# A change to a kernel

A Trainium2 kernel in raw Bass. Each change is traced through the code before it is run; then its result is given, and at the end why.

## The inputs

The reference program's inputs, by name, type and shape:

~~~text
x: float32 [8, 256, 128]
ctx_1024: float32 [8, 64, 128]
mask_BxS2_bk0: bool [8, 64]
L0_xattn_Wq: float32 [128, 128]
L0_xattn_bq: float32 [128]
L0_xattn_Wk: float32 [128, 128]
L0_xattn_bk: float32 [128]
L0_xattn_Wv: float32 [128, 128]
L0_xattn_bv: float32 [128]
L0_xattn_Wo: float32 [128, 128]
L0_xattn_bo: float32 [128]
L0_ffn_gate_w: float32 [128, 8]
L0_ffn_c_fc: float32 [8, 128, 512]
L0_ffn_fc_bias: float32 [8, 1, 512]
L0_ffn_c_proj: float32 [8, 512, 128]
L0_ffn_proj_bias: float32 [8, 1, 128]
L1_xattn_Wq: float32 [1024, 128]
L1_xattn_bq: float32 [1024]
L1_xattn_Wk: float32 [1024, 128]
L1_xattn_bk: float32 [1024]
L1_xattn_Wv: float32 [1024, 128]
L1_xattn_bv: float32 [1024]
L1_xattn_Wo: float32 [128, 1024]
L1_xattn_bo: float32 [128]
L1_ffn_Wq: float32 [128, 128]
L1_ffn_Wk: float32 [128, 128]
L1_ffn_Wv: float32 [128, 128]
L1_ffn_Wo: float32 [128, 128]
L1_ffn_bo: float32 [128]
L1_ffn_Wr: float32 [128, 8]
L1_ffn_We1: float32 [8, 128, 512]
L1_ffn_be1: float32 [8, 512]
L1_ffn_We2: float32 [8, 512, 128]
L1_ffn_be2: float32 [8, 128]
L1_ffn_ln1_g: float32 [128]
L1_ffn_ln1_b: float32 [128]
L1_ffn_ln2_g: float32 [128]
L1_ffn_ln2_b: float32 [128]
L2_xattn_Wq: float32 [128, 128]
L2_xattn_bq: float32 [128]
L2_xattn_Wkv: float32 [128, 256]
L2_xattn_bkv: float32 [256]
L2_xattn_Wout: float32 [128, 128]
L2_xattn_bout: float32 [128]
L2_ffn_gate_w: float32 [8, 128]
L2_ffn_ln_w: float32 [128]
L2_ffn_ln_b: float32 [128]
L2_ffn_fc1s: float32 [8, 512, 128]
L2_ffn_b1s: float32 [8, 512]
L2_ffn_fc2s: float32 [8, 128, 512]
L2_ffn_b2s: float32 [8, 128]
L3_xattn_fm_w: float32 [8, 8]
L3_xattn_fm_b: float32 [8]
L3_xattn_fc_w: float32 [128, 256]
L3_xattn_fc_b: float32 [128]
L3_ffn_weight: float32 [128, 128]
L3_ffn_alpha: float32 [1]
L3_ffn_bias: float32 [128]
~~~

## The kernel

This version passes the check below. Parts that the changes do not touch are left out, as marked.

~~~python
from contextlib import ExitStack
import numpy as np
import concourse.bass as bass
from concourse import mybir
F32 = mybir.dt.float32
F32R = mybir.dt.float32r
I32 = mybir.dt.int32
BF16 = mybir.dt.bfloat16
ALU = mybir.AluOpType
ACT = mybir.ActivationFunctionType
X_AXIS = mybir.AxisListType.X
B, TQ, D = 8, 256, 128
N = B * TQ
NT = N // 128
TK = 64
H, HD = 16, 8
C = H // 2
HD1 = 64
E, F = 8, 512
# ... lines 20 to 22 left out
def wait(eng, sem, value):
    if isinstance(value, int) and value <= 0:
        return
    eng.wait_ge(sem, value)
# ... lines 27 to 94 left out
def build(nc, t):
    cols = packs()
    with ExitStack() as ctx:
        def sb(name, shape, dt=F32):
            return ctx.enter_context(nc.sbuf_tensor(name, shape, dt))
        def sem(name):
            return ctx.enter_context(nc.semaphore(name))
        ps = ctx.enter_context(nc.psum_tensor("ps", [128, 8, 512], F32))
        cw = sb("cw", [128, cols.width])
        x = sb("x", [128, NT, D])
        xn = sb("xn", [128, NT, D])
# ... lines 106 to 119 left out
        xs = sb("xs", [128, 2, 2, D])
# ... lines 121 to 133 left out
        class AttnSignals:
            def __init__(self):
# ... lines 136 to 145 left out
                self.raw_done = sem("attn_raw_done")
# ... lines 147 to 159 left out
                self.y_done = sem("attn_y_done")
        class MoeSignals:
            def __init__(self):
                self.logits = sem("moe_logits")
# ... lines 164 to 169 left out
        class RowSignals:
            def __init__(self):
# ... lines 172 to 184 left out
                self.y_done = sem("row_y_done")
# ... lines 186 to 188 left out
        class ChoiceSignals:
            def __init__(self):
# ... lines 191 to 198 left out
                self.biased = sem("choice_biased")
                self.added = [sem("choice_added0"), sem("choice_added1")]
                self.back = [sem(f"choice_back{k}") for k in range(4)]
        class WideSignals:
            def __init__(self):
# ... lines 204 to 228 left out
                self.y_done = sem("wide_y_done")
        class SelfSignals:
            def __init__(self):
                self.ones = sem("self_ones")
                self.qk_raw = sem("self_qk_raw")
                self.raw_done = sem("self_raw_done")
# ... lines 235 to 250 left out
                self.y_done = sem("self_y_done")
# ... lines 252 to 264 left out
        rstd_done, xn_done, xT_raw = sem("ln_rstd_done"), sem("ln_xn_done"), sem("ln_xT_raw")
        ln_xT_done, ln_x_done, ln_saved = sem("ln_xT_done"), sem("ln_x_done"), sem("ln_saved")
        ln_scaled, ln_shift = sem("ln_scaled"), sem("ln_shift")
        shift = sb("shift", [128, 2, 2])
        class Norm:
# ... lines 270 to 281 left out
            def dve_stats(self, v, b, u):
                v.wait_ge(in_x, 16)
                wait(v, rstd_done, self.n0 + b)
                v.sem_inc(passed, 1)
                made = [marked(v.bn_stats(stats[:, u, k, :], self.tile(2 * b + k))) for k in range(2)]
                for k in range(2):
                    v.wait_ge(chain, made[k])
                    v.sem_inc(passed, 1)
                    v.bn_aggr(mv[:, u, k, :], stats[:, u, k, :]).then_inc(aggr_done, 1)
            def pool_rstd(self, g, b, u):
                g.wait_ge(aggr_done, 2 * (self.n0 + b) + 2)
                g.sem_inc(passed_pool, 1)
                g.tensor_scalar(rstd[:, u, :], mv[:, u, :, 1], self.eps, None, ALU.add).then_inc(eps_done, 1)
                g.wait_ge(eps_done, self.n0 + b + 1)
                g.tensor_tensor(rstd[:, u, :], rstd[:, u, :], K("minus_half"), ALU.pow).then_inc(rstd_done, 1)
            def pool_shift(self, g, b, u):
                g.wait_ge(rstd_done, self.n0 + b + 1)
                g.tensor_tensor(shift[:, u, :], mv[:, u, :, 0], rstd[:, u, :], ALU.mult).then_inc(ln_shift, 1)
                g.wait_ge(ln_shift, 2 * (self.f0 + b) + 1)
                g.tensor_scalar(shift[:, u, :], shift[:, u, :], -1.0, None, ALU.mult).then_inc(ln_shift, 1)
            def act_apply(self, a, b, u):
                wait(a, xT_raw, self.n0 + b)
                a.wait_ge(ln_shift, 2 * (self.f0 + b) + 2)
                for k in range(2):
                    ins = a.activation(xs[:, u, k, :], self.tile(2 * b + k), ACT.Identity, bias=shift[:, u, k:k + 1], scale=rstd[:, u, k:k + 1])
                ins.then_inc(xn_done, 1)
            def dve_apply(self, v, b, u):
                wait(v, xT_raw, self.n0 + b)
                v.wait_ge(rstd_done, self.n0 + b + 1)
                for k in range(2):
                    ins = v.scalar_tensor_tensor(xs[:, u, k, :], self.tile(2 * b + k), mv[:, u, k, 0:1],
                                                 rstd[:, u, k:k + 1].to_broadcast([128, D]), ALU.subtract, ALU.mult)
                if self.affine is None:
                    ins.then_inc(xn_done, 1)
                    return
                ins.then_inc(ln_scaled, 1)
                g, c = (K(n).unsqueeze(1).to_broadcast([128, 2, D]) for n in self.affine)
                v.wait_ge(ln_scaled, 2 * (self.a0 + b) + 1)
                v.tensor_tensor(xs[:, u, :, :], xs[:, u, :, :], g, ALU.mult).then_inc(ln_scaled, 1)
                v.wait_ge(ln_scaled, 2 * (self.a0 + b) + 2)
                out = xs[:, u, :, :] if self.rows is None else self.rows[:, bass.ds(2 * b, 2), :]
                v.tensor_tensor(out, xs[:, u, :, :], c, ALU.add).then_inc(xn_done, 1)
            def pe_transpose(self, p, b, u, bank):
                p.wait_ge(xn_done, self.n0 + b + 1)
                for k in range(2):
                    ins = p.transpose(bank[:, 128 * k:128 * k + 128], xs[:, u, k, :], ident)
                ins.then_inc(xT_raw, 1)
            def act_xT(self, a, b, u, bank):
                a.wait_ge(xT_raw, self.n0 + b + 1)
                a.activation(xnT[:, bass.ds(b * TQ, TQ)], bank, ACT.Copy).then_inc(ln_xT_done, 1)
            def pool_save(self, g, b, u):
                g.wait_ge(xn_done, self.n0 + b + 1)
                g.tensor_copy(self.keep[:, bass.ds(2 * b, 2), :], xs[:, u, :, :]).then_inc(ln_saved, 1)
        class PreSignals:
            def __init__(self):
                self.aggr_done = sem("pre_aggr_done")
                self.rstd_done = sem("pre_rstd_done")
                self.xn_done = sem("pre_xn_done")
                self.xT_raw = sem("pre_xT_raw")
# ... lines 341 to 347 stand in the diff
            def __init__(self, order, after=(), landed=None, more=None):
                self.n0, self.s, self.after, self.landed, self.more = B * order, pre_signals, after, landed, more
            def dve_stats(self, v, b):
                s, u = self.s, b % 2
                if b == 0:
                    for sm, value in self.after:
                        v.wait_ge(sm, value)
                if self.landed is not None:
                    sm, value = self.landed[b]
                    v.wait_ge(sm, value)
# ... lines 358 to 364 stand in the diff
                    v.wait_ge(chain, made[k])
                    v.sem_inc(passed, 1)
                    v.bn_aggr(pre_mv[:, u, k, :], pre_stats[:, u, k, :]).then_inc(s.aggr_done, 1)
            def pool_rstd(self, g, b):
# ... lines 369 to 384 stand in the diff
                p.wait_ge(s.xn_done, self.n0 + b + 1)
                for k in range(2):
                    ins = p.transpose(PRE_XT[:, 128 * k:128 * k + 128], pre_xs[:, b % 2, k, :], ident)
                ins.then_inc(s.xT_raw, 1)
            def act_xT(self, a, b):
                s = self.s
                a.wait_ge(s.xT_raw, self.n0 + b + 1)
                a.activation(xnT[:, TQ * b:TQ * b + TQ], PRE_XT, ACT.Copy).then_inc(s.xT_done, 1)
# ... lines 393 to 396 left out
        keys_r = sb("keys_r", [128, H, TQ], F32R)
        queries_r = sb("queries_r", [128, 2, 2, 4, TQ], F32R)
# ... lines 399 to 404 left out
        class XAttn:
            def __init__(self, layer, order, pre, ln, pe_after=(), sync_after=None, pool_after=()):
                self.pe_after, self.pool_after = pe_after, pool_after
                self.sync_after = pe_after if sync_after is None else sync_after
                parts = 2 if layer == 3 else 1
                self.L, self.parts, self.pre, self.ln = layer, parts, pre, ln
                self.n0 = B * order
                self.m0, self.q0 = B * order, order
# ... lines 413 to 444 left out
            def act_prepare(self, a):
                s, P = self.s, self.parts
                for part in range(P):
                    if part > 0:
                        a.wait_ge(s.k_split, self.q0 + part)
                    for t_ in range(4):
# ... lines 451 to 454 left out
                        elif part == 0:
                            ins = a.activation(dst, ps[:, 2 + t_, :], ACT.Exp, bias=K("fmb"))
                        else:
                            ins = a.activation(dst, ps[:, 2 + t_, :], ACT.Exp, bias=nfmb[:, 0:1], scale=-1.0)
                    ins.then_inc(s.k_done, 1)
                if P == 2:
                    a.wait_ge(s.v_raw, self.q0 + 1)
                    a.wait_ge(s.v_zero, self.q0 + 1)
                    for j in range(2):
                        for b0 in (0, 4):
                            for sg in range(2):
                                ins = a.activation(self.v_place(j, b0, sg), self.v_raw(j, b0), ACT.Exp, scale=1.0 - 2.0 * sg)
# ... lines 467 to 486 left out
                    ins.then_inc(s.v_done, 1)
            def pool_prepare(self, g):
                for sm, value in self.pool_after:
# ... lines 490 to 496 stand in the diff
                p.wait_ge(s.v_done, self.q0 + 1)
                p.wait_ge(s.k_split, self.q0 + P)
                def body(i, u, has):
                    w = 1 - u
                    if has(1):
                        b = i - 1
                        n = self.n0 + b
                        p.wait_ge(s.q_split, self.m0 + b + 1)
                        p.wait_ge(s.kb_done, self.m0 + P * b + P)
                        wait(p, s.mT_done, n)
                        wait(p, s.on_done, 2 * (self.m0 + b - 1))
# ... lines 508 to 517 left out
                    for r in range(2):
                        if has(0):
                            wait(p, s.raw_done, 2 * (self.m0 + i) + r)
                            if r == 0:
                                wait(p, ln_x_done, self.ln.r0 + i - 2)
                                p.wait_ge(self.pre.s.xT_done, self.pre.n0 + i + 1)
# ... lines 524 to 527 left out
                        if has(2) and r < P:
                            b = i - 2
                            if r == 0:
                                p.wait_ge(s.p_done, 2 * (self.n0 + b) + 2)
                                wait(p, s.on_done, 2 * (self.m0 + b))
                            wait(p, s.acc_out, self.m0 + P * b + r)
# ... lines 534 to 543 left out
                    if has(2):
                        b = i - 2
                        p.wait_ge(s.acc_out, self.m0 + P * b + P)
                        for k in range(2):
# ... lines 548 to 562 stand in the diff
                            if g == 0:
                                p.wait_ge(s.mT_done, n + 1)
                            wait(p, s.p_done, 2 * n - 1 + g)
                            for c in range(4 * g, 4 * g + 4):
# ... lines 567 to 570 left out
                                ins = p.matmul(out, sel_r[:, c, :], nmaxT[:, w, :], start=False, stop=True)
                            ins.then_inc(s.s_done, 1)
                        if has(2) and g == 0:
                            p.wait_ge(s.on_done, 2 * (self.m0 + b) + 2)
# ... lines 575 to 582 stand in the diff
                            wait(p, s.oT_done, self.m0 + P * b + g)
                            for k in range(2):
                                ins = p.transpose(ps[:, 7, 128 * k:128 * k + 128], on[:, k, g, :], ident)
                            ins.then_inc(s.oT_raw, 1)
                    if has(2):
                        p.wait_ge(s.oT_done, self.m0 + P * b + P)
# ... lines 589 to 593 left out
                        ins.then_inc(s.y_done, 1)
                self.rounds(body)
            def act(self, a):
                s, P = self.s, self.parts
                def body(i, u, has):
                    w = 1 - u
                    for r in range(2):
                        if has(0):
                            if r == 0:
                                wait(a, s.q_split, self.m0 + i)
                            a.wait_ge(s.q_raw, 2 * (self.m0 + i) + r + 1)
                            if P == 1:
                                for k in range(2):
                                    ins = a.activation(q_raw[:, 512 * r + 256 * k:512 * r + 256 * k + 256], ps[:, 7, 256 * k:256 * k + 256],
                                                       ACT.Identity, bias=K(f"bq{self.L}")[:, 2 * r + k:2 * r + k + 1])
                            else:
                                a.activation(q_raw[:, 512 * r:512 * r + 512], ps[:, 7, :], ACT.Exp, bias=K("fmb"))
                                ins = a.activation(q_raw[:, 1024 + 512 * r:1536 + 512 * r], ps[:, 7, :], ACT.Exp, bias=nfmb[:, 0:1], scale=-1.0)
                            ins.then_inc(s.raw_done, 1)
                        if has(2) and r < P:
                            b = i - 2
                            if r == 0:
                                wait(a, s.o_done, 2 * (self.m0 + b))
                            a.wait_ge(s.pv_done, self.m0 + P * b + r + 1)
                            a.activation(acc[:, 512 * r:512 * r + 512], ps[:, 6, :], ACT.Copy).then_inc(s.acc_out, 1)
                    if has(1):
                        n = self.n0 + i - 1
                        a.wait_ge(s.mT_raw, n + 1)
# ... lines 622 to 629 stand in the diff
                            wait(a, s.pv_done, self.m0 + P * (i - 2))
                            a.activation(pT[:, w, 4 * g:4 * g + 4, :].rearrange("p c q -> p (c q)"),
                                         S4[g].rearrange("p a n -> p (a n)"), ACT.Exp, scale=self.scale).then_inc(s.p_done, 1)
                        if has(2) and g < P:
# ... lines 634 to 639 stand in the diff
                def body(i, u, has):
                    w = 1 - u
                    if has(1):
                        n = self.n0 + i - 1
                        for k in range(2):
# ... lines 645 to 654 stand in the diff
                        wait(v, s.q_split, m)
                        upper_made = marked(v.tensor_scalar(q_upper[:, 0:1024 * P].bitcast(I32), q_raw[:, 0:1024 * P].bitcast(I32), -4096,
                                                            K("split_sign")[:, 0:1].bitcast(I32), ALU.bitwise_and, ALU.bitwise_xor))
                    if has(2):
                        b = i - 2
                        m = self.m0 + b
                        for k in range(2):
                            v.wait_ge(s.o_done, 2 * m + k + 1)
                            wait(v, s.oT_raw, self.m0 + P * b)
# ... lines 664 to 666 left out
                            for part in range(P):
                                ins = v.tensor_tensor(
                                    on[:, k, part, :].rearrange("p (c j d) -> p c j d", c=C, j=2),
                                    o[:, :, 0:16 * P].rearrange("p c (j s d) -> p c j s d", j=2, s=P)[:, :, :, part, :],
                                    sums.unsqueeze(3).to_broadcast([128, C, 2, HD]), ALU.mult)
# ... lines 672 to 676 left out
                                               K("split_all")[:, 0:1], q_upper[:, 0:1024 * P], ALU.mult, ALU.add).then_inc(s.q_split, 1)
                    if has(2):
                        v.wait_ge(s.y_done, self.n0 + b + 1)
                        tiles = x[:, bass.ds(2 * b, 2), :]
# ... lines 681 to 688 stand in the diff
                def body(i, u, has):
                    if has(0):
                        if isinstance(i, int) and i == 0:
                            g.wait_ge(s.k_split, self.q0 + P)
                            g.wait_ge(s.v_done, self.q0 + 1)
                        wait(g, s.s_done, 2 * (self.n0 + i) - 2)
                        for part in range(P):
# ... lines 696 to 707 stand in the diff
        identr = sb("identr", [128, 128], F32R)
        identr_done = sem("identr_done")
        beta_dram = nc.dram_tensor("beta_rows", (B, C, 128), F32).ap()
# ... lines 711 to 723 left out
        small = sb("small", [128, 32])
        owner_f, owner = sb("owner_f", [1, 2 * N // 128 + E]), sb("owner", [1, 2 * N // 128 + E], I32)
        pos_back = sb("pos_back", [128, 2 * NT], I32)
# ... lines 727 to 730 left out
        rc = {n: sb(f"rc_{n}", [128, NT]) for n in ("m1", "m2", "idx", "e2", "den", "p1", "p2")}
        thr = sb("thr", [128, 1], I32)
        step4, cand4 = sb("step4", [128, 4], I32), sb("cand4", [128, 4], I32)
        cnt = sb("cnt", [128, 2])
        cnt3 = sb("cnt3", [128, 3], BF16)
        same_bf = sb("same_bf", [128, 128], BF16)
        idx = sb("idx", [128, 2 * N // 128 + E], I32)
# ... lines 738 to 742 left out
        class Moe:
# ... lines 744 to 747 left out
            def pe_logits(self, p):
                p.wait_ge(ln_xT_done, self.before.t0 + B)
                for t_ in range(NT):
                    ins = p.matmul(ps[:, 0, E * t_:E * t_ + E], xnT[:, 128 * t_:128 * t_ + 128], K(f"gate{self.L}"), start=True, stop=True)
                ins.then_inc(self.s.logits, 1)
# ... lines 753 to 756 left out
            def probs(self, v):
                s = self.s
                after = lambda ins: v.wait_ge(s.chain, self.link(ins))
                v.wait_ge(s.logits, self.L + 1)
                lg = tiles8(ps[:, 0, 0:128])
                after(v.tensor_reduce(rc["m1"][:, :], lg, X_AXIS, ALU.max))
                v.tensor_tensor(rt["val"][:, :, :], lg, bc(rc["m1"]), ALU.subtract).then_inc(s.logits_read, 1)
                v.wait_ge(s.exp_out, self.r0 + 1)
# ... lines 765 to 768 left out
            def act_probs(self, a):
                a.wait_ge(self.s.logits_read, self.r0 + 1)
                a.activation(rt["tmp"][:, :, :], rt["val"][:, :, :], ACT.Exp).then_inc(self.s.exp_out, 1)
            def top2(self, v):
# ... lines 773 to 784 left out
                v.tensor_tensor(rc["p2"][:, :], rc["m2"][:, :], rc["m1"][:, :], ALU.subtract).then_inc(s.logits_read, 1)
            def dve_logits(self, v):
                v.wait_ge(self.s.logits, self.L + 1)
# ... lines 788 to 790 left out
            def act_pair(self, a, n):
                a.wait_ge(self.s.logits_read, self.r0 + n)
                a.activation(rc["e2"][:, :], rc["p2"][:, :], ACT.Exp).then_inc(self.s.exp_out, 1)
            def pair_probs(self, v, n):
                after = lambda ins: v.wait_ge(self.s.chain, self.link(ins))
                v.wait_ge(self.s.exp_out, self.r0 + n)
# ... lines 797 to 828 left out
        BLOCKS = [E * CAP0 // 128, 2 * N // 128 + E]
        row_signals = RowSignals()
# ... lines 831 to 837 left out
        class Experts:
# ... lines 839 to 849 left out
            def dve_positions(self, v):
# ... lines 851 to 894 left out
                for q in range(4):
                    at = 8 * q
                    v.tensor_tensor(lane[:, at:at + 8, :], pos_lo[:, at:at + 8].unsqueeze(2).to_broadcast([128, 8, 128]),
                                    K("iota").bitcast(I32).unsqueeze(1).to_broadcast([128, 8, 128]), ALU.is_equal).then_inc(self.s.lanes_done, 1)
# ... lines 899 to 907 left out
            def sync_rows(self, sp):
                rows = self.rows.rearrange("(t p) n -> p t n", p=128)
                for b in range(B):
                    sp.wait_ge(ln_saved, self.norm.k0 + b + 1)
                    sp.dma_start(rows[:, 2 * b:2 * b + 2, :], self.norm.keep[:, 2 * b:2 * b + 2, :]).then_inc(self.s.rows_out, 16)
            def sync_first(self, sp):
                sp.wait_ge(self.moe.s.logits, self.L + 1)
# ... lines 915 to 920 left out
            def sync(self, sp):
                s, per = self.s, CAP0 // 128
                results = self.results.rearrange("(b p) n -> p b n", p=128)
                for b in range(self.n):
                    sp.wait_ge(s.y_done, self.n0 + b + 1)
# ... lines 926 to 954 left out
            def pe_transpose(self, p, b):
                s = self.s
                slot, count = self.ring(b)
                p.wait_ge(s.row_in[slot], count)
                if b >= 2:
                    p.wait_ge(s.t_done, self.n0 + b - 1)
                p.transpose(ps[:, b % 2, 0:128], tok_x[:, slot, :], ident).then_inc(s.t_raw, 1)
# ... lines 962 to 977 left out
            def pe_fc2(self, p, b):
# ... lines 979 to 983 left out
                if b >= 2:
                    p.wait_ge(s.y_done, self.n0 + b - 1)
# ... lines 986 to 1002 left out
            def act(self, a):
                s = self.s
                for b in range(self.n):
# ... lines 1006 to 1008 left out
                    for c in range(FC):
                        ins = a.activation(tok_h[:, b % 2, c, :], ps[:, 2 + b % 2, 128 * c:128 * c + 128], self.gelu,
                                           bias=self.slot(b).bias1[:, c:c + 1])
# ... lines 1012 to 1018 left out
            def dve_pick(self, v, b):
                s = self.s
                if b >= 3:
                    v.wait_ge(s.y_done, self.n0 + b - 2)
# ... lines 1023 to 1040 left out
            def dve_result(self, v, b):
# ... lines 1042 to 1047 left out
                v.tensor_tensor(tok_y[:, b % 4, :], ps[:, 4 + b % 2, 0:128], self.slot(b).bias2, ALU.add).then_inc(s.y_done, 1)
# ... lines 1049 to 1056 left out
        class Choice:
# ... lines 1058 to 1071 left out
            def sync_first(self, sp):
                sp.wait_ge(self.moe.logits, 3)
                for e in range(6):
                    self.sync_weights(sp, e)
            def sync_zeros(self, sp):
                s = self.s
                sp.wait_ge(s.base_done, 1)
                sp.dma_start(sums1_dram.rearrange("(t p) n -> p t n", p=128), xn[:, :, :]).then_inc(s.sums_out, 16)
            def pool_zeros(self, g):
                g.memset(xn[:, :, :], 0.0).then_inc(self.s.base_done, 1)
            def sync_rows(self, sp):
# ... lines 1083 to 1087 left out
                for b in range(B):
                    sp.wait_ge(xn_done, self.inner.n0 + b + 1)
# ... lines 1090 to 1093 left out
            def sync_rest(self, sp):
                s = self.s
                sums = sums_dram.rearrange("(t p) n -> p t n", p=128)
                for e in range(6, E):
                    sp.wait_ge(self.r.fc2_done, self.n0 + e - 5)
                    sp.wait_ge(s.biased, e - 5)
# ... lines 1100 to 1103 left out
                for k in range(4):
                    sp.dma_start(x[:, 4 * k:4 * k + 4, :], sums[:, 4 * k:4 * k + 4, :]).then_inc(s.back[k], 16)
                    sp.dma_start(xn[:, 4 * k:4 * k + 4, :], sums1[:, 4 * k:4 * k + 4, :]).then_inc(s.back[k], 16)
# ... lines 1107 to 1149 left out
            def dve_lists(self, v):
# ... lines 1151 to 1165 left out
                v.tensor_tensor(pairs(oh_hi), rank_hi.unsqueeze(2).to_broadcast([128, NT * E, 16]), iota, ALU.is_equal).then_inc(s.routed, 1)
# ... lines 1167 to 1170 left out
                v.tensor_tensor(slot_rows.rearrange("p (a b) -> p a b", a=8), slot_list.unsqueeze(1).to_broadcast([128, 8, 16]),
                                K("slot_low").unsqueeze(2).to_broadcast([128, 8, 16]), ALU.mult).then_inc(s.routed, 1)
# ... lines 1173 to 1215 left out
            def pe_transpose(self, p, e):
                s, u = self.r, e % 2
                p.wait_ge(s.row_in[e % 4], 4 * self.n0 + 32 * (e // 4) + 32)
                if e >= 2:
                    p.wait_ge(s.t_done, self.n0 + e - 1)
                for h in range(2):
                    ins = p.transpose(ps[:, u, 128 * h:128 * h + 128], xg[:, e, h, 0:D], ident)
                ins.then_inc(s.t_raw, 1)
# ... lines 1224 to 1253 left out
            def act(self, a):
                s = self.r
                for e in range(E):
# ... lines 1257 to 1259 left out
                    for c in range(FC):
                        a.wait_ge(s.fc1_done, self.n0 + FC * e + 2 * (c // 2) + 2)
                        a.activation(hg[:, u, c, :], ps[:, 2 + 2 * u + c // 2, 256 * (c % 2):256 * (c % 2) + 256], ACT.Gelu_apprx_tanh,
                                     bias=self.slots[e % 6].bias1[:, c:c + 1]).then_inc(s.gelu_done, 1)
# ... lines 1264 to 1351 left out
        keep = on[:, :, :, :].rearrange("p k a d -> p (k a d)")
# ... lines 1353 to 1361 left out
        class Wide:
# ... lines 1363 to 1400 left out
            def act_prepare(self, a):
                s = self.s
                a.wait_ge(s.zero, 1)
                for c in range(C):
# ... lines 1405 to 1407 left out
                    for kind in range(2):
                        bias = K("bk1" if kind == 0 else "bv1")
# ... lines 1410 to 1417 left out
            def dve_prepare(self, v):
                s = self.s
                for k in range(4):
                    v.wait_ge(row_signals.y_out[k], 16 * BLOCKS[0] // 4)
# ... lines 1422 to 1453 left out
                v.tensor_tensor(beta_parts[:, 1, :], beta_flat, beta_parts[:, 0, :], ALU.subtract).then_inc(s.part_done, 1)
# ... lines 1455 to 1474 left out
            def pe(self, p):
# ... lines 1476 to 1478 left out
                def body(t):
                    if t < 2 * B:
                        b, k = t // 2, t % 2
                        p.wait_ge(ln_xT_done, self.before.t0 + b + 1)
# ... lines 1483 to 1491 left out
                    if t >= 7 and t % 2 == 1:
                        b = (t - 7) // 2
                        p.wait_ge(ln_x_done, self.ln.r0 + b + 1)
# ... lines 1495 to 1503 left out
                    if 0 <= t - 3 < 2 * B:
# ... lines 1505 to 1507 left out
                        if k == 0 and b >= 2:
                            p.wait_ge(ln_x_done, self.ln.r0 + b - 1)
                            p.wait_ge(ln_xT_done, self.ln.t0 + b - 1)
                        for c in range(C):
                            ins = p.matmul(ps[:, b % 2, 128 * k:128 * k + 128], by_key[:, n % 2, c, :], VW[:, b, c, :], start=(c == 0), stop=(c == C - 1))
                        ins.then_inc(s.y_done, 1)
                self.units(body)
            def act(self, a):
                s = self.s
                def body(t):
# ... lines 1518 to 1526 left out
                    if 0 <= t - 2 < 2 * B:
                        n = t - 2
                        a.wait_ge(s.pt_raw, n + 1)
                        if n >= 2:
                            a.wait_ge(s.y_done, n - 1)
# ... lines 1532 to 1534 left out
            def dve(self, v):
                s = self.s
                heads = lambda ap: ap.rearrange("p (h k) -> p h k", k=TK)
                def body(t):
                    if t < 2 * B:
# ... lines 1540 to 1545 left out
                        v.tensor_tensor(heads(weighed[t % 3]), banks, nmax[:, u, 0, 0:H].unsqueeze(2).to_broadcast([128, H, TK]),
                                        ALU.subtract).then_inc(s.sub_done, 1)
# ... lines 1548 to 1555 left out
                    if t >= 5 and t % 2 == 1 and (t - 5) // 2 < B:
                        b = (t - 5) // 2
                        v.wait_ge(s.y_done, 2 * b + 2)
                        tiles = x[:, 2 * b:2 * b + 2, :]
                        v.tensor_tensor(tiles, tiles, ps[:, b % 2, 0:256].rearrange("p (a d) -> p a d", a=2), ALU.add).then_inc(ln_x_done, 1)
                        v.wait_ge(ln_x_done, self.ln.r0 + b + 1)
                        self.ln.dve_stats(v, b, b % 2)
                self.units(body)
            def pool(self, g):
                s = self.s
                def body(t):
# ... lines 1567 to 1577 left out
                    if 0 <= t - 1 < 2 * B:
# ... lines 1579 to 1581 left out
                        g.tensor_tensor(probs, probs, rsum[:, n % 2, :].unsqueeze(2).to_broadcast([128, H, TK]), ALU.mult).then_inc(s.pn_done, 1)
# ... lines 1583 to 1600 left out
        class SelfAttn:
# ... lines 1602 to 1608 left out
            def pe(self, p):
# ... lines 1610 to 1644 left out
                def project(b, r):
                    if r == 0:
                        p.wait_ge(ln_xT_done, self.before.t0 + b + 1)
                    wait(p, s.raw_done, 4 * b + r)
# ... lines 1649 to 1657 left out
                def body(i, is_in):
                    o, b, n = i - 3, i - 2, i - 1
                    for g in range(NG):
# ... lines 1661 to 1673 left out
                        if g == 3 and is_in(o):
                            p.wait_ge(s.on_done, 2 * o + 2)
                            if is_in(i - 4):
                                p.wait_ge(ln_xT_done, self.ln.t0 + i - 3)
# ... lines 1678 to 1682 left out
                        if g == 3 and is_in(o):
# ... lines 1684 to 1688 left out
                            ins.then_inc(s.y_done, 1)
                        if g >= 4 and is_in(n):
                            natural(n, g - 4)
                        if g >= 4 and is_in(i):
                            if g == 4:
                                wait(p, ln_x_done, self.ln.r0 + o + 1 if is_in(o) else 0)
                                wait(p, ln_xT_done, self.ln.t0 + i - 3 if is_in(i - 4) else 0)
# ... lines 1696 to 1709 left out
            def act(self, a):
                s = self.s
                def body(i, is_in):
                    o, b, n = i - 3, i - 2, i - 1
                    for g in range(NG):
                        if is_in(b):
                            a.wait_ge(s.s_done, NG * b + g + 1)
                            wait(a, s.pv_done, 4 * b + g // 2 - 1)
                            a.activation(spT[g % 4].rearrange("p h c q -> p (h c q)"),
                                         ps[:, 2 + 2 * (g % 2):4 + 2 * (g % 2), :].rearrange("p a n -> p (a n)"), ACT.Exp,
                                         scale=HD ** -0.5).then_inc(s.p_done, 1)
                        if g == 0 and is_in(i - 4):
                            self.ln.act_xT(a, i - 4, i % 2, ps[:, 7, 0:256])
                        if g == 3 and is_in(o):
                            a.wait_ge(s.oT_raw, o + 1)
                            wait(a, s.y_done, o)
                            a.activation(oT[:, 0, :], ps[:, 7, 0:256], ACT.Copy).then_inc(s.oT_done, 1)
                        if g >= 4 and is_in(i):
# ... lines 1728 to 1730 left out
                            a.activation(raw[:, 512 * r:512 * r + 512], ps[:, 7, :], ACT.Copy).then_inc(s.raw_done, 1)
# ... lines 1732 to 1748 left out
            def dve_split(self, v, b, half, order, out):
                s = self.s
                both = raw[:, 1024 * half:1024 * half + 1024]
                v.wait_ge(s.raw_done, 4 * b + 2 * half + 2)
# ... lines 1753 to 1768 left out
            def dve(self, v):
# ... lines 1770 to 1776 left out
                def body(i, is_in):
# ... lines 1778 to 1786 left out
                    if is_in(o):
                        v.wait_ge(s.y_done, o + 1)
                        v.tensor_tensor(res[:, 2 * o:2 * o + 2, :], xn[:, 2 * o:2 * o + 2, :],
                                        ps[:, 7, 256:512].rearrange("p (a d) -> p a d", a=2), ALU.add).then_inc(ln_x_done, 1)
                        v.wait_ge(ln_x_done, self.ln.r0 + o + 1)
# ... lines 1792 to 1801 left out
            def pool(self, g):
                s = self.s
                def body(i, is_in):
                    o, b, n = i - 3, i - 2, i - 1
                    for t_ in range(4):
                        if is_in(n):
# ... lines 1808 to 1810 left out
                            g.tensor_tensor(skblk[:, 4 * t_:4 * t_ + 4, :], kp[:, SK * t_:SK * t_ + SK].unsqueeze(1).to_broadcast([128, 4, SK]),
                                            K("quad_mask").unsqueeze(2).to_broadcast([128, 4, SK]), ALU.mult).then_inc(s.kblk_done, 1)
# ... lines 1813 to 1820 left out
        class Ternary:
# ... lines 1822 to 1838 left out
            def pe(self, p):
                s = self.s
                p.wait_ge(s.w_done, 1)
                def body(i, u, has):
                    if has(0):
                        p.wait_ge(ln_xT_done, self.before.t0 + i + 1)
# ... lines 1845 to 1853 left out
            def act(self, a):
                s = self.s
                def body(i, u, has):
                    if has(0):
                        a.wait_ge(s.o_raw, i + 1)
                        wait(a, s.t_done, i - 1)
                        a.activation(yT3[:, u, :], ps[:, 2 + u, 0:256], ACT.Identity, bias=K("b3")).then_inc(s.o_done, 1)
# ... lines 1861 to 1869 left out
            def sync(self, sp):
                s = self.s
                for b in range(B):
                    sp.wait_ge(s.x_done, b + 1)
# ... lines 1874 to 1880 stand in the diff
        ln_b = Norm(x, 1e-5, residual=False)
        nb = NormPhase(ln_b, dve_after=[(row_signals.returned, 2 * NT)])
        ln_c = Norm(x, 1e-5, keep=xn, shifted=True)
        wide = Wide(ln_b, ln_c)
        ln_d = Norm(res, 1e-6, affine=("ln1_g", "ln1_b"), keep=res)
        selfa = SelfAttn(ln_c, ln_d)
        m1 = Moe(1, ln_d)
        x1 = Experts(1, ln_d, m1, ACT.Gelu, res)
# ... lines 1889 to 1902 stand in the diff
        @block.sync
        def _(sp):
            a0.sync_prepare(sp)
# ... lines 1906 to 1909 left out
            c2.sync_zeros(sp)
# ... lines 1911 to 1913 left out
            wide.sync_prepare(sp)
            x0.sync(sp)
            wide.sync_beta(sp)
            wide.sync(sp)
            a2.sync_prepare(sp)
# ... lines 1919 to 1921 left out
            c2.sync_first(sp)
            c2.sync_rows(sp)
            a3.sync_prepare(sp)
            c2.sync_rest(sp)
            fin.sync(sp)
        @block.vector
        def _(v):
# ... lines 1929 to 1935 left out
            m0.dve_logits(v)
# ... lines 1937 to 2016 left out
        def _(g):
# ... lines 2018 to 2020 left out
            g.wait_ge(c2.s.sums_out, 16)
# ... lines 2022 to 2138 left out
~~~

## The check

Each version is built for the chip and then run in the instruction-level simulator with its race detector on. The run must end, and the outputs must be finite and agree with the reference within bounds. A version can fail by a data race, a semaphore race, a deadlock, NaN or inf, wrong values, a read of memory that it has not written, or a refusal by the build. The simulator fills memory that was never written with NaN and refuses most reads of bytes that still belong to an earlier tile.

## Change 1, to the kernel above

~~~diff
--- before.py
+++ after.py
@@ -341,7 +341,7 @@
                 self.xT_done = sem("pre_xT_done")
         pre_signals = PreSignals()
         pre_stats, pre_mv = sb("pre_stats", [128, 2, 2, 6]), sb("pre_mv", [128, 2, 2, 2])
-        pre_rstd = sb("pre_rstd", [128, 2, 2])
+        pre_rstd, pre_shift = sb("pre_rstd", [128, 2, 2]), sb("pre_shift", [128, 2, 2])
         pre_xs = kT[:, 0, :].rearrange("p (u k d) -> p u k d", u=2, k=2)
         PRE_XT = ps[:, 7, 256:512]
         class PreNorm:
@@ -358,7 +358,7 @@
                     v.sem_inc(passed, 1)
                     tiles = x[:, 2 * b:2 * b + 2, :]
                     linked(v, v.tensor_tensor(tiles, tiles, self.more[:, 2 * b:2 * b + 2, :], ALU.add))
-                wait(v, s.rstd_done, 2 * (self.n0 + b - 1))
+                wait(v, s.rstd_done, 4 * (self.n0 + b - 1))
                 v.sem_inc(passed, 1)
                 made = [marked(v.bn_stats(pre_stats[:, u, k, :], x[:, 2 * b + k, :])) for k in range(2)]
                 for k in range(2):
@@ -369,16 +369,21 @@
                 s, u = self.s, b % 2
                 g.wait_ge(s.aggr_done, 2 * (self.n0 + b) + 2)
                 g.sem_inc(passed_pool, 1)
+                if b >= 2:
+                    g.wait_ge(s.xn_done, self.n0 + b - 1)
                 g.tensor_scalar(pre_rstd[:, u, :], pre_mv[:, u, :, 1], 1e-5, None, ALU.add).then_inc(s.rstd_done, 1)
-                g.wait_ge(s.rstd_done, 2 * (self.n0 + b) + 1)
+                g.wait_ge(s.rstd_done, 4 * (self.n0 + b) + 1)
                 g.tensor_tensor(pre_rstd[:, u, :], pre_rstd[:, u, :], K("minus_half"), ALU.pow).then_inc(s.rstd_done, 1)
-            def dve_apply(self, v, b):
+                g.wait_ge(s.rstd_done, 4 * (self.n0 + b) + 2)
+                g.tensor_tensor(pre_shift[:, u, :], pre_mv[:, u, :, 0], pre_rstd[:, u, :], ALU.mult).then_inc(s.rstd_done, 1)
+                g.wait_ge(s.rstd_done, 4 * (self.n0 + b) + 3)
+                g.tensor_scalar(pre_shift[:, u, :], pre_shift[:, u, :], -1.0, None, ALU.mult).then_inc(s.rstd_done, 1)
+            def act_apply(self, a, b):
                 s, u = self.s, b % 2
-                wait(v, s.xT_raw, self.n0 + b - 1)
-                v.wait_ge(s.rstd_done, 2 * (self.n0 + b) + 2)
+                wait(a, s.xT_raw, self.n0 + b - 1)
+                a.wait_ge(s.rstd_done, 4 * (self.n0 + b) + 4)
                 for k in range(2):
-                    ins = v.scalar_tensor_tensor(pre_xs[:, u, k, :], x[:, 2 * b + k, :], pre_mv[:, u, k, 0:1],
-                                                 pre_rstd[:, u, k:k + 1].to_broadcast([128, D]), ALU.subtract, ALU.mult)
+                    ins = a.activation(pre_xs[:, u, k, :], x[:, 2 * b + k, :], ACT.Identity, bias=pre_shift[:, u, k:k + 1], scale=pre_rstd[:, u, k:k + 1])
                 ins.then_inc(s.xn_done, 1)
             def pe_transpose(self, p, b):
                 s = self.s
@@ -490,7 +495,7 @@
                     g.wait_ge(sm, value)
                 g.memset(self.v_all, 0.0).then_inc(self.s.v_zeroing, 1)
             def rounds(self, body):
-                for i in range(-2, B + 3):
+                for i in range(-3, B + 4):
                     body(i, i % 2, lambda lag, i=i: 0 <= i - lag < B)
             def pe(self, p):
                 s, P, CG = self.s, self.parts, self.CG
@@ -548,15 +553,13 @@
                             for g in range(2 * P):
                                 ins = p.transpose(ps[:, (6, 1)[k], 128 * g:128 * g + 128], acc[:, 256 * g + 128 * k:256 * g + 128 * k + 128], ident)
                             ins.then_inc(s.o_done, 1)
-                    if has(3):
+                    if has(4) or has(-1):
                         if has(0):
                             p.wait_ge(s.raw_done, 2 * (self.m0 + i) + 2)
-                        wait(p, ln_x_done, self.ln.r0 + i - 2)
-                        self.ln.pe_transpose(p, i - 3, w, ps[:, 7, 0:256])
+                        wait(p, ln_x_done, self.ln.r0 + min(max(i - 2, 0), B))
+                    if has(4):
+                        self.ln.pe_transpose(p, i - 4, u, ps[:, 7, 0:256])
                     if has(-1):
-                        if has(0):
-                            p.wait_ge(s.raw_done, 2 * (self.m0 + i) + 2)
-                        wait(p, ln_x_done, self.ln.r0 + i - 2)
                         self.pre.pe_transpose(p, i + 1)
                     for g in range(2):
                         if has(1):
@@ -575,8 +578,8 @@
                             if has(0):
                                 p.wait_ge(s.raw_done, 2 * (self.m0 + i) + 2)
                             wait(p, ln_x_done, self.ln.r0 + b)
-                            if has(3):
-                                p.wait_ge(ln_xT_done, self.ln.t0 + i - 2)
+                            if has(4):
+                                p.wait_ge(ln_xT_done, self.ln.t0 + i - 3)
                             if has(-1):
                                 p.wait_ge(self.pre.s.xT_done, self.pre.n0 + i + 2)
                         if has(2) and g < P:
@@ -622,8 +625,8 @@
                         a.activation(nmaxT[:, w, :], MT_RAW, ACT.Copy).then_inc(s.mT_done, 1)
                     if has(-1):
                         self.pre.act_xT(a, i + 1)
-                    if has(3):
-                        self.ln.act_xT(a, i - 3, w, ps[:, 7, 0:256])
+                    if has(4):
+                        self.ln.act_xT(a, i - 4, u, ps[:, 7, 0:256])
                     for g in range(2):
                         if has(1):
                             a.wait_ge(s.s_done, 2 * n + g + 1)
@@ -634,6 +637,10 @@
                             wait(a, s.y_done, self.n0 + b)
                             a.wait_ge(s.oT_raw, self.m0 + P * b + g + 1)
                             a.activation(oT[:, g, :], ps[:, 7, 0:256], ACT.Copy).then_inc(s.oT_done, 1)
+                    if has(-2):
+                        self.pre.act_apply(a, i + 2)
+                    if has(3):
+                        self.ln.act_apply(a, i - 3, w)
                 self.rounds(body)
             def dve(self, v):
                 s, P, CG = self.s, self.parts, self.CG
@@ -645,10 +652,6 @@
                             v.wait_ge(s.nat_done, 2 * n + k + 1)
                             v.tensor_reduce(nmax[:, w, k, 0:H], ps[:, 2 * k:2 * k + 2, :].rearrange("p a (h k) -> p (a h) k", k=TK),
                                             X_AXIS, ALU.max, negate=True).then_inc(s.max_done, 1)
-                    if has(-1):
-                        self.pre.dve_apply(v, i + 1)
-                    if has(3):
-                        self.ln.dve_apply(v, i - 3, w)
                     if has(0):
                         m = self.m0 + i
                         v.wait_ge(s.raw_done, 2 * m + 2)
@@ -681,8 +684,8 @@
                         v.tensor_tensor(tiles, tiles, ps[:, 7, 256:512].rearrange("p (a d) -> p a d", a=2), ALU.add).then_inc(ln_x_done, 1)
                         v.wait_ge(ln_x_done, self.ln.r0 + b + 1)
                         self.ln.dve_stats(v, b, u)
-                    if has(-2):
-                        self.pre.dve_stats(v, i + 2)
+                    if has(-3):
+                        self.pre.dve_stats(v, i + 3)
                 self.rounds(body)
             def pool(self, g):
                 s, P = self.s, self.parts
@@ -696,12 +699,13 @@
                             g.tensor_tensor(kb[:, u, part, :, :].rearrange("p (t h) k -> p t h k", t=4),
                                             k_split[:, part, :, bass.ds(i * TK, TK)].unsqueeze(2).to_broadcast([128, 4, 4, TK]),
                                             K("quad_mask").unsqueeze(1).unsqueeze(3).to_broadcast([128, 4, 4, TK]), ALU.mult).then_inc(s.kb_done, 1)
+                    if has(4) and self.ln.keep is not None:
+                        self.ln.pool_save(g, i - 4, u)
                     if has(2):
                         self.ln.pool_rstd(g, i - 2, u)
-                    if has(-2):
-                        self.pre.pool_rstd(g, i + 2)
-                    if has(3) and self.ln.keep is not None:
-                        self.ln.pool_save(g, i - 3, 1 - u)
+                        self.ln.pool_shift(g, i - 2, u)
+                    if has(-3):
+                        self.pre.pool_rstd(g, i + 3)
                 self.rounds(body)
         nfmb = sb("nfmb", [128, 1])
         sel_r = sb("sel_r", [128, C, 128], F32R)
@@ -1874,7 +1878,7 @@
                     sp.dma_start(t["out"][:, 2 * b:2 * b + 2, :], x[:, 2 * b:2 * b + 2, :]).then_inc(s.out_done, 16)
                 sp.wait_ge(s.out_done, 16 * B)
         pre0 = PreNorm(0, after=[(in_x, 16)])
-        ln_a = Norm(x, 1e-5, keep=xn)
+        ln_a = Norm(x, 1e-5, keep=xn, shifted=True)
         a0 = XAttn(0, 0, pre0, ln_a)
         m0 = Moe(0, ln_a)
         x0 = Experts(0, ln_a, m0, ACT.Gelu, x)
@@ -1889,14 +1893,14 @@
         ln_e = Norm(res, 1e-6, affine=("ln2_g", "ln2_b"), residual=False, transposed=False)
         ne = NormPhase(ln_e, add_to=x, returns=x1)
         pre2 = PreNorm(1, after=[(xT_raw, ln_e.n0 + B)])
-        a2 = XAttn(2, 1, pre2, Norm(x, 1e-5, keep=xn), [(row_signals.y_done, sum(BLOCKS))], sync_after=[(wide.s.y_done, 2 * B)],
+        a2 = XAttn(2, 1, pre2, Norm(x, 1e-5, keep=xn, shifted=True), [(row_signals.y_done, sum(BLOCKS))], sync_after=[(wide.s.y_done, 2 * B)],
                    pool_after=[(row_signals.fc2_done, sum(BLOCKS))])
         ln_g = Norm(xn, 1e-5, affine=("lnw", "lnb"), residual=False, rows=xn_rows, transposed=False)
         m2 = Moe(2, a2.ln)
         c2 = Choice(a2.ln, ln_g, m2.s)
         ng = NormPhase(ln_g, dve_after=[(ln_saved, a2.ln.k0 + B)])
         pre3 = PreNorm(2, landed=[(c2.s.back[b // 2], 32) for b in range(B)], more=xn)
-        a3 = XAttn(3, 2, pre3, Norm(x, 1e-5), [(c2.s.biased, E)], sync_after=[(m2.s.logits, 3)],
+        a3 = XAttn(3, 2, pre3, Norm(x, 1e-5, shifted=True), [(c2.s.biased, E)], sync_after=[(m2.s.logits, 3)],
                    pool_after=[(c2.s.idx_done, 1)])
         fin = Ternary(a3.ln)
         block = ctx.enter_context(nc.Block())
~~~

### Trace

1. Hunks in order.
- `pre_shift` [128,2,2] F32 is new, 16 bytes a partition.
- `PreNorm.dve_stats`: the wait on `s.rstd_done` is rescaled to 4 per batch.
- `pool_rstd` gains a wait on `xn_done` and two ops writing `pre_shift`; `dve_apply` becomes `act_apply`.
- `rounds` runs i = -3..11.
- PE: `ln.pe_transpose` moves from lag 3 to lag 4, and its bank 7 waits are merged and clamped; the `ln_xT_done` wait becomes `t0 + i - 3`.
- ACT: `ln.act_xT` moves to lag 4; `pre.act_apply(i + 2)` and `ln.act_apply(i - 3, w)` end the round.
- DVE: both applies go; `pre.dve_stats` runs at i+3.
- Pool: `pool_save(i - 4)` comes first, then `pool_rstd`, `pool_shift` and `pre.pool_rstd(i + 3)`.
- `ln_a`, `a2.ln` and `a3.ln` get `shifted=True`.

2. Pre counts. Batch b adds four to `s.rstd_done`, all on Pool, with in-chain waits 4(n0+b)+1, +2 and +3. ACT waits +4. DVE waits 4(n0+b-1), which is the end of batch b-2, the last reader of `pre_mv[:, u]`. With n0=0, b=0 gives -4 and b=1 gives 0, both skipped on fresh slots; b=2 gives 4; b=7 gives 24. The new shift read of `pre_mv` is inside those four.

3. Can Pool overwrite `pre_rstd`/`pre_shift` under ACT? Batch b≥2 waits `xn_done >= n0+b-1`, the apply of b-2. For b=0 and 1 of layers 2 and 3, the DVE statistics start after `xT_raw` of `ln_e` or after `c2.s.back`, far past the previous layer's applies. `aggr_done` carries that to Pool.

4. `pre_xs` aliases `kT[:, 0, :]`, and the writer is now ACT at round -2. Does the key split read `kT`? `k_split` is awaited by ACT, PE and Pool, which points to DVE as its producer; the split lines are left out. The old `dve_apply` wrote the alias on DVE in program order. The new write waits `rstd_done` of batch 0, which follows `aggr_done`, a DVE instruction of the rounds behind the preparation in the strict FIFO. On the printed lines it is ordered.
Slot reuse: b=2 waits `xT_raw >= n0+1`, the transpose of batch 0; b=7 waits n0+6, the transpose of batch 5.

5. Startup by hand.
- Round -3: DVE stats(0), Pool chain(0).
- Round -2: ACT apply(0); DVE stats(1), Pool chain(1).
- Round -1: PE transpose(0), ACT xT(0), apply(1); Pool chain(2) needs `xn_done` n0+1, made at round -2.
- Round 0: `q` needs `pre.s.xT_done` n0+1, from round -1.
In general Pool chain(i+3) needs apply(i+1) from ACT round i-1, and ACT apply(i+2) needs transpose(i) from PE round i-1. There is no cycle.

6. Main norm slots. `ln.act_apply(i-3, w)`: at i=3, b=0 and w=0; at i=10, b=7 and w=1. PE uses `(i-4, u)`: i=4 gives 0,0 and i=11 gives 7,1. Pool save uses the same pair. All match.

7. Is `rstd[:, u]`/`shift[:, u]` overwritten for b=i-2 while ACT still reads them for i-4? With `keep`, `pool_save(i-4)` first waits that `xn_done`. `a3.ln` has no `keep`, so another path is needed. `dve_stats(b)` follows `y_done` of b, from the end of PE round i, and PE in that round has passed `ln.pe_transpose(i-4)`, whose wait is `xn_done >= n0+i-3`. So `aggr_done` implies ACT has finished i-4, for i=4..9. At i=2 and 3 the slots hold an earlier norm's finished values.

8. `mv[:, u]` gains a Pool reader in `pool_shift`. DVE batch b waits `rstd_done >= n0+b`, made by Pool's rstd(b-1). Pool reached that only after `g.wait_ge(ln_shift, 2 * (self.f0 + b) + 1)` for b-2, so the read has completed. Across norms, batch 1 waits rstd(0) of the new norm, behind shift(7) of the old one.

9. `xs[:, u]`: ACT writes batch b while Pool may be saving b-2? The save is issued at Pool round b+2, just before rstd(b) and shift(b), and ACT waits for shift(b). The Trainium skill's GPSIMD page says each core begins the next instruction only after its own share of the last, and completion joins all eight cores. Completion of shift(b) thus covers the save. The PE read of b-2 is covered by `xT_raw >= n0+b`.

10. Bank 7, middle round i=5. `q(5)` writes all columns after `ln_x_done` r0+3 and `pre.s.xT_done` n0+6; last round's `ln_xT_done` wait has already held PE. Then PE waits `raw_done` for both halves, transposes ln(1) into 0:256 and pre(6) into 256:512. ACT first waits pre `xT_raw`, later on PE than the ln transpose, and matmuls complete in program order, so ACT never reads while those writes run. The next write, `oT`, waits `ln_xT_done` t0+2 and `pre.s.xT_done` n0+7. Then `y` follows `oT_done`; round 6 waits r0+4, DVE's read of `y`.

11. Bank 7, tail. Round 9 has lag 2, so the waits hold. Round 10 waits r0+min(8,8) and transposes ln(6); no lag-2 block follows. Round 11 writes ln(7) into 0:256: has ACT finished reading ln(6)? `pe_transpose(7)` needs `xn_done` n0+8, set by `act_apply(7)`, behind `act_xT(6)` on ACT in round 10. ScalarE is strict FIFO per the Trainium skill's PSUM page, and `act_apply` itself marks two activations by the second one's increment. Ordered.
At i=-1 the clamp gives r0+0, already reached by earlier residual norms; layer 0 skips it.

12. Round-to-round cycle. ACT `act_apply(i-3)` needs shift(i-3) from Pool round i-1 and transpose(i-4) from PE round i. Pool round i-1 needs DVE round i-1 and the ACT apply of round i-2. PE round i needs kb(i-1), at the head of Pool round i-1. No edge returns to ACT's end of round i.

13. Removed DVE waits: `xT_raw` and `rstd_done`. The q split still waits `raw_done` and `q_split`; `nmax` waits `nat_done`; `x` is added to after `y_done`, which descends from the pre apply that read it. Statistics keep their own waits. The later ACT read of `x` precedes the final transpose and save that open the next phase.

14. `xn_done` now mixes ACT and DVE increments by norm. `ln_b` starts after the experts return, `ln_g` after `ln_saved` of all eight, and `a2.ln` after `xT_raw` of `ln_e`, so phases do not overlap. `f0` is assigned in lines left out; `ln_c` already uses it beside unshifted norms. New ops are fp32 SBUF on Pool and an ACT Identity with [128,1] scale and bias, all legal; (x-m)r = xr-mr up to rounding. Growth is 16 bytes.

15. Forecast: no failure follows from the printed lines. The riskiest new accesses are the ACT write into `kT` at round -2, closed by the `4 * (self.n0 + b) + 4` wait, and the round 11 write to bank 7, closed by `xn_done` behind `act_xT(6)`. What remains is the hidden `f0` bookkeeping and the hidden key split.

Verdict before the run: it passes the check (chance of passing: 83 in 100).

### Result

The version passed the check. It also gave the right result on a Trainium2 chip.

## Why change 1 passed

A near version failed with a data race:

~~~text
RaceCondition: Single-core race (core 0)
READ(xs) without proper synchronization with prior op WRITE(xs) which is Activation instruction #53, but this READ is only synchronized with Activation instructions through #49.
Prior Instruction I-12374 : ACT Activation wait:S[ln_shift]>=2 out=[dt.float32@xs_set:[[512, 128], [1, 128]]] in=[dt.float32@x_set:[[2048, 128], [1, 128]], dt.float32@shift_set:[[4, 128], [1, 1]], dt.float32@rstd_set:[[4, 128], [1, 1]], 0] func=ActivationFunctionType.Identity 
Current Instruction I-14439 :  PL TensorCopy wait:S[ln_xn_done]>=1 out=[dt.float32@xn_set:[[2048, 128], [1, 256]]] in=[dt.float32@xs_set:[[512, 128], [1, 256]]]  update:S[ln_saved]++1
~~~

From that version to this one:

~~~diff
--- before.py
+++ after.py
@@ -653,6 +653,4 @@
                             v.tensor_reduce(nmax[:, w, k, 0:H], ps[:, 2 * k:2 * k + 2, :].rearrange("p a (h k) -> p (a h) k", k=TK),
                                             X_AXIS, ALU.max, negate=True).then_inc(s.max_done, 1)
-                    if has(3):
-                        self.ln.dve_apply(v, i - 3, w)
                     if has(0):
                         m = self.m0 + i
~~~

The riskiest point is the meaning of `xn_done` once the apply moves to ACT. `pool_save` waits only `g.wait_ge(xn_done, self.n0 + b + 1)` before copying `xs[:, u, :, :]`. That count proves ACT's write only if ACT alone raises it for this norm. Removing `self.ln.dve_apply(v, i - 3, w)` from the DVE round leaves `self.ln.act_apply(a, i - 3, w)` as the sole producer. Pool, PE and the slot reuse then all wait on the real writer.

The near version kept both. With `affine` None, `dve_apply` writes the same `xs` slot and also ends in `ins.then_inc(xn_done, 1)`. The message names the result: I-12374 is ACT's Identity write of `xs`, waiting `S[ln_shift]>=2`. I-14439 is Pool's TensorCopy into `xn`, waiting `S[ln_xn_done]>=1`. For batch 0 of `ln_a`, DVE's increment can meet that wait while ACT is still writing, so the read is synchronised only through Activation #49 and not #53.

The rule comes from the code and the message: a count raised by compute instructions, as here, orders a reader only behind the engine whose increments are needed to reach it, up to those increments, and behind what that engine had itself waited for. The near version on a chip: not run.

The trace in hindsight. The forecast was right. Steps 1 and 14 decide it, though thinly: "both applies go" and "`xn_done` now mixes ACT and DVE increments by norm", with separate phases. The trace never says that one leftover `dve_apply` would raise the same count and write the same `xs` slot, and its final step names `kT` and bank 7 as the riskiest places. Recounted: the batch 7 statistics wait is 24, `act_apply(7)` falls in round 10 with w=1, and ln(7) is transposed in round 11. Step 4 (key split) and the `f0` remark in step 14 rest on left-out lines. The pass shows no race over `kT` or bank 7 in the simulator; the chip run shows right values there.

To carry over. When a write moves from one engine to another, check that the old writer is gone and that every wait on the shared count for that write can be met only with the new writer's increment.
